# A change to a kernel

A Trainium2 kernel in raw Bass. Each change is traced through the code before it is run; then its result is given, and at the end why.

## The inputs

From the reference program:

~~~python
kernel_name = 'mk_seq_postln_d2_jaxref_r8_37b009'
~~~

The reference program's inputs, by name, type and shape:

~~~text
L0_attn_x: float32 [2, 2048, 256]
L0_ffn_gate_W_packed: int32 [2048, 128]
L0_ffn_gate_scales: float32 [2048, 8]
L0_ffn_up_W_packed: int32 [2048, 128]
L0_ffn_up_scales: float32 [2048, 8]
L0_ffn_down_W_packed: int32 [256, 1024]
L0_ffn_down_scales: float32 [256, 64]
L1_attn_W_in: float32 [1156, 256]
L1_attn_W_conv: float32 [640, 1, 4]
L1_attn_b_conv: float32 [640]
L1_attn_dt_bias: float32 [4]
L1_attn_A_log: float32 [4]
L1_attn_D: float32 [4]
L1_attn_norm_w: float32 [512]
L1_attn_W_out: float32 [256, 512]
L1_ffn_w_gate: float32 [256, 1024]
L1_ffn_w_up: float32 [256, 1024]
L1_ffn_w_down: float32 [1024, 256]
~~~

## The kernel

This version passes the check below. Parts that the changes do not touch are left out, as marked.

~~~python
from contextlib import ExitStack
import concourse.bass as bass
from concourse import mybir
ALU = mybir.AluOpType
ACT = mybir.ActivationFunctionType
F32 = mybir.dt.float32
F32R = mybir.dt.float32r
BF16 = mybir.dt.bfloat16
I32 = mybir.dt.int32
AX_X = mybir.AxisListType.X
P = 128
BATCH, SEQ, H = 2, 2048, 256
T = BATCH * SEQ
TOK = 512
NT = TOK // P
GROUPS = T // TOK
GPB = GROUPS // BATCH
KT = H // P
# ... lines 19 to 27 left out
RANK = 4
MB = MLP1 // RANK // P
# ... lines 30 to 32 left out
RES = 4
W1_PIECE = 3 * KT * MLP1 // GROUPS
def exact3(pe, out, w_hi, w_lo, m_hi, m_lo, start, stop, **kw):
    pe.matmul(out, w_hi, m_lo, start=start, stop=False, **kw)
    pe.matmul(out, w_lo, m_hi, start=False, stop=False, **kw)
    return pe.matmul(out, w_hi, m_hi, start=False, stop=stop, **kw)
def build(nc, x_in, xt_in, codes, scales, w_in, conv_w, conv_b, dt_bias, a_log, d_skip, norm_w, w_out, w_mlp1, out):
    ctx = ExitStack()
    with ctx:
# ... lines 42 to 47 left out
        bank = [ctx.enter_context(nc.psum_tensor(f"bank{i}", [P, 512], F32)) for i in range(8)]
        ps_gate, ps_up, ps_down, ps_t = bank[0:2], bank[2:4], bank[4:6], bank[6:8]
# ... lines 50 to 53 left out
        def rows_of(half):
            return slice(half * D_STATE, (half + 1) * D_STATE)
# ... lines 56 to 59 left out
        def acs_lane(n):
            return lane_q if isinstance(n, int) and n == 0 else lane_p
        def z_lane(n, t):
            if isinstance(n, int) and n == 0:
                return (lane_p, lane_r, lane_r, lane_p)[t]
            return (lane_p, lane_p, lane_p, lane_q)[t]
        def seg_lane(t, more=True):
            return (lane_r, lane_p, lane_r if more else lane_q, lane_p if more else lane_q)[t]
# ... lines 68 to 73 stand in the diff
        ident = wide_i[:, P:2 * P]
        m_half = sb("m_half", [P, NT], F32)
        eps4 = sb("eps4", [P, NT], F32)
        upto = sb("upto", [P, P], F32)
        below = sb("below", [P, P], F32)
        below_r = sb("below_r", [P, P], F32R)
        ones = sb("ones", [P, D_STATE], F32)
        eps_rms = sb("eps_rms", [P, 1], F32)
# ... lines 82 to 84 left out
        a4 = sb("a4", [P, HEADS], F32)
        d4 = sb("d4", [P, HEADS], F32)
        nw = sb("nw", [P, HEADS], F32)
        tail = sb("tail", [P, BATCH, XB, TAPS - 1], F32)
        hfix = sb("hfix", [P, BATCH, XB, TAPS - 1], F32)
        hpart = sb("hpart", [P, 2, XB, TAPS - 1], F32)
        win_h = sb("win_h", [P, KT, D_IN], F32R)
        win_l = sb("win_l", [P, KT, D_IN], F32R)
# ... lines 93 to 98 stand in the diff
        st6 = sb("st6", [P, NT, 6], F32)
        mv = sb("mv", [P, NT, 2], F32)
        ve = sb("ve", [P, NT], F32)
        rstd = sb("rstd", [P, NT], F32)
        st6b = sb("st6b", [P, NT, 6], F32)
        mvb = sb("mvb", [P, NT, 2], F32)
        nmr = sb("nmr", [P, NT], F32)
        veb = sb("veb", [P, NT], F32)
# ... lines 107 to 136 left out
        xt_rows = xg[:, 0].rearrange("p t c -> p (t c)")
# ... lines 138 to 199 left out
        dh = ds("dh", [P, MB, RANK, TOK])
        dab = ds("dab", [P, MB, RANK, TOK])
        beats = ds("beats", [P, 6, TOK], BF16)
        rank = ds("rank", [P, RANK, TOK], BF16)
        dhh = ds("dhh", [P, MB, RANK, TOK], F32R)
        dhl = ds("dhl", [P, MB, RANK, TOK], F32R)
        res = ds("res", [P, RES, NT, H])
# ... lines 207 to 313 left out
        d_tl = sem("x3t_lo_ready")
# ... lines 315 to 321 left out
        d_sel = sem("kept_ready")
        d_hi = sem("kept_hi_ready")
        d_lo = sem("kept_lo_ready")
        d_down = sem("mlp1_down_done")
        d_y = sem("mlp1_sum_ready")
        d_ln = sem("ln4_stats")
        d_lnr = sem("ln4_rstd")
        d_out = sem("output_ready")
        d_st = sem("output_stored")
# ... lines 331 to 335 left out
        out_rows = out.rearrange("(g t p) c -> g p t c", p=P, t=NT)
# ... lines 337 to 347 left out
        FROM_1 = [s_y, c_xtk, c_gm, c_bw, c_yo, c_g1, c_ds, c_y3, c_ss, c_rr, c_yo2, d_y]
        FROM_16 = [s_x2st, d_st, *c_x3st]
        @block.sync
        def _(sp):
            def load_x(f):
                sp.dma_start(xall[:, f], x_rows[f]).then_inc(s_x[f], 16)
            def load_codes(j):
                u = j % 2
                if j > 1:
                    sp.wait_ge(s_wf, 2 * (j - 1))
                sp.dma_start(wq[:, u], codes[j]).then_inc(s_w[u], 16)
                sp.dma_start(sc[:, u], scales[j]).then_inc(s_w[u], 16)
            def load_front(g):
                if g > 0:
                    sp.wait_ge(s_xt_lo, g)
                sp.dma_start(xt_rows.rearrange("p (k n) -> p k n", k=KT), xt_cols[g]).then_inc(s_xg, 16)
            def store_x2(g):
                sp.wait_ge(s_x2, NT * (g + 1))
                sp.dma_start(x2_rows[g], xo[:]).then_inc(s_x2st, 16)
            for s_ in FROM_1:
                sp.sem_inc(s_, 1)
            for s_ in FROM_16:
                sp.sem_inc(s_, 16)
# ... lines 371 to 379 left out
            for dst, src in ((cw[:], conv_w), (cb[:], conv_b), (nw[:], norm_w), (dtb[:], dt_bias.broadcast_to([P, HEADS])),
                             (a4[:], a_log.broadcast_to([P, HEADS])), (d4[:], d_skip.broadcast_to([P, HEADS]))):
                sp.dma_start(dst, src).then_inc(c_small, 16)
# ... lines 383 to 387 left out
            sp.wait_ge(s_wlo, 2 * JOBS)
            sp.dma_start(win_raw[:], w_in).then_inc(c_wc_raw, 16)
            sp.dma_start(wo_raw[:], w_out).then_inc(c_wc_raw, 16)
# ... lines 391 to 393 left out
            sp.wait_ge(s_xt_lo, GROUPS)
            sp.wait_ge(s_x2st, 16 * (GROUPS - 2) + 16)
            for q in range(2):
                sp.dma_start(xg[:, q], x2_rows[q * GPB]).then_inc(c_xg[q], 16)
            store_x2(GROUPS - 2)
            sp.wait_ge(s_down, GROUPS)
            sp.dma_start(w1_raw[:], w_mlp1[0]).then_inc(c_w1r, 16)
            store_x2(GROUPS - 1)
            sp.wait_ge(s_x2st, 16 * GROUPS + 16)
            def store_x3(b, i, half, k):
                sp.wait_ge(c_x3, k + 2)
                sp.dma_start(x3_rows[b * GPB + i, :, 2 * half:2 * half + 2], y3[:, 2 * half:2 * half + 2]).then_inc(c_x3st[half], 16)
            def step(s, b, i, more):
                k = NT * s
                if more or b == 0:
                    sp.wait_ge(c_w1l, s + 1)
                    sp.dma_start(w1_raw[:], w_mlp1[s + 1]).then_inc(c_w1r, 16)
                if more:
                    sp.wait_ge(c_rest, s + 1)
                    sp.dma_start(xg[:, b], x2_rows[b * GPB + i + 1]).then_inc(c_xg[b], 16)
                elif b == 0:
                    for half in range(2):
                        sp.wait_ge(c_x3st[half], 16 * s + 16)
                    sp.wait_ge(c_rest, s + 1)
                    sp.dma_start(xg[:, 0], x3_rows[0]).then_inc(d_x, 16)
                store_x3(b, i, 0, k)
                store_x3(b, i, 1, k + 2)
            with sp.Fori(0, GPB - 1) as i:
                step(2 * i, 0, i, True)
                step(2 * i + 1, 1, i, True)
            step(GROUPS - 2, 0, GPB - 1, False)
            step(GROUPS - 1, 1, GPB - 1, False)
            for half in range(2):
                sp.wait_ge(c_x3st[half], 16 * GROUPS + 16)
            def load_x3(g):
# ... lines 429 to 434 stand in the diff
            load_x3(1)
            with sp.Fori(2, GROUPS) as g:
# ... lines 437 to 444 stand in the diff
            pool.memset(m_half[:], -0.5).then_inc(s_const, 1)
            pool.memset(eps4[:], EPS).then_inc(s_const, 1)
            pool.memset(eps_rms[:], EPS * D_INNER).then_inc(s_const, 1)
            pool.memset(upto[:], 1.0).then_inc(s_const, 1)
            pool.memset(below[:], 1.0).then_inc(s_const, 1)
            pool.memset(ones[:], 1.0).then_inc(s_const, 1)
            pool.wait_ge(s_const, 7)
            pool.affine_select(out=ident, in_=ident, compare_op=ALU.not_equal, fill=1.0, base=0,
# ... lines 453 to 459 left out
            def weights_lo(j):
                if j == JOBS // 2:
                    pool.wait_ge(s_xs_free, GROUPS)
                for nib in range(2):
                    pool.wait_ge(s_whi, 2 * j + nib + 1)
                    pool.tensor_tensor(w0_lo(j)[:, nib], wf[:, nib], w0_hi(j)[:, nib].bitcast(F32),
                                       ALU.subtract).then_inc(s_wlo, 1)
            def inv_std(f, mv_, ve_, r_, s_in, s_out):
                pool.wait_ge(s_in, 2 * NT * (f + 1))
                pool.tensor_tensor(ve_[:], mv_[:, :, 1], eps4[:], ALU.add).then_inc(s_out, 1)
                pool.wait_ge(s_out, 2 * f + 1)
                pool.tensor_tensor(r_[:], ve_[:], m_half[:], ALU.pow).then_inc(s_out, 1)
            weights_lo(0)
            inv_std(0, mv, ve, rstd, s_ln1, s_ln1r)
            for j in range(1, 8):
                weights_lo(j)
            inv_std(1, mv, ve, rstd, s_ln1, s_ln1r)
# ... lines 477 to 480 left out
            for k in range(HEADS):
                pool.tensor_scalar(wo_raw[:, k], wo_raw[:, k], nw[:, k:k + 1], float(D_INNER) ** 0.5, ALU.mult,
                                   ALU.mult).then_inc(c_wcs, 1)
# ... lines 484 to 487 left out
            pool.tensor_tensor(win_l[:], win_raw[:], win_h[:].bitcast(F32), ALU.subtract).then_inc(c_wch, 1)
            pool.tensor_tensor(wo_l[:], wo_raw[:], wo_h[:].bitcast(F32), ALU.subtract).then_inc(c_wch, 1)
            with pool.Fori(1, GROUPS - 1) as g:
                inv_std(g - 1, mvb, veb, rstdb, s_ln2, s_ln2r)
                inv_std(g + 1, mv, ve, rstd, s_ln1, s_ln1r)
            inv_std(GROUPS - 2, mvb, veb, rstdb, s_ln2, s_ln2r)
            def halo_terms(n, b):
                if not isinstance(n, int) or n > 1:
                    pool.wait_ge(c_xin, XB * (n - 1))
                weight = [cw[:, :, tap:tap + 1].broadcast_to([P, XB, TAPS - 1 - tap]) for tap in range(TAPS - 1)]
                pool.tensor_tensor(hfix[:, b], tail[:, b], weight[0], ALU.mult).then_inc(c_fix, 1)
                pool.tensor_tensor(hpart[:, 0, :, 0:2], tail[:, b, :, 1:3], weight[1], ALU.mult).then_inc(c_fix, 1)
                pool.tensor_tensor(hpart[:, 1, :, 0:1], tail[:, b, :, 2:3], weight[2], ALU.mult).then_inc(c_fix, 1)
                pool.wait_ge(c_fix, FIX * n + 2)
                pool.tensor_tensor(hfix[:, b, :, 0:2], hfix[:, b, :, 0:2], hpart[:, 0, :, 0:2], ALU.add).then_inc(c_fix, 1)
                pool.wait_ge(c_fix, FIX * n + 4)
                pool.tensor_tensor(hfix[:, b, :, 0:1], hfix[:, b, :, 0:1], hpart[:, 1, :, 0:1], ALU.add).then_inc(c_fix, 1)
# ... lines 505 to 507 left out
            inv_std(GROUPS - 1, mvb, veb, rstdb, s_ln2, s_ln2r)
            def rates_split(n):
                pool.wait_ge(c_dtc, DT_STEPS * (n + 1))
                pool.wait_ge(c_seg, NT * n)
                pool.tensor_tensor(adt_h[:], adt[:], ones[:, 0:NT * HEADS].rearrange("p (t h) -> p t h", h=HEADS),
                                   ALU.mult).then_inc(c_ahl, 1)
                pool.wait_ge(c_ahl, 2 * n + 1)
                pool.tensor_tensor(adt_l[:], adt[:], adt_h[:].bitcast(F32), ALU.subtract).then_inc(c_ahl, 1)
                pool.wait_ge(c_ahl, 2 * n + 2)
            def masked_decay(n, t):
                mask = upto[:].unsqueeze(1).broadcast_to([P, HEADS, P])
                pool.tensor_tensor(au_h[:, t], mask, adt_h[:, t].bitcast(F32).unsqueeze(2).broadcast_to([P, HEADS, P]),
                                   ALU.mult).then_inc(c_au, 1)
                pool.tensor_tensor(au_l[:, t], mask, adt_l[:, t].unsqueeze(2).broadcast_to([P, HEADS, P]),
                                   ALU.mult).then_inc(c_au, 1)
            def inv_std_chunk(k, c):
                pool.wait_ge(c_ln3, 2 * k + 2)
                pool.tensor_tensor(ve[:, c:c + 1], mv[:, c, 1:2], eps4[:, 0:1], ALU.add).then_inc(c_ln3r, 1)
                pool.wait_ge(c_ln3r, 4 * k + 1)
                pool.tensor_tensor(rstd[:, c:c + 1], ve[:, c:c + 1], m_half[:, 0:1], ALU.pow).then_inc(c_ln3r, 1)
                pool.tensor_tensor(nmr[:, c:c + 1], wide_i[:, 0:1], mv[:, c, 0:1], ALU.subtract).then_inc(c_ln3r, 1)
                pool.wait_ge(c_ln3r, 4 * k + 3)
                pool.tensor_tensor(nmr[:, c:c + 1], nmr[:, c:c + 1], rstd[:, c:c + 1], ALU.mult).then_inc(c_ln3r, 1)
            def inv_rms(k, u):
                pool.wait_ge(c_ss, k + 1 + 1)
                pool.wait_ge(c_y3, (k if isinstance(k, int) and k == 0 else k - 1) + 1)
                pool.tensor_tensor(rr[:, u:u + 1], ss[:, u:u + 1], eps_rms[:], ALU.add).then_inc(c_rr, 1)
                pool.wait_ge(c_rr, 2 * k + 1 + 1)
                pool.tensor_tensor(rr[:, u:u + 1], rr[:, u:u + 1], m_half[:, 0:1], ALU.pow).then_inc(c_rr, 1)
            def x_skip(k, u):
                pool.wait_ge(c_xtk, k + 1 + 1)
                if not isinstance(k, int) or k > 0:
                    pool.wait_ge(c_g1, k)
                pool.tensor_tensor(xd[:, u], xtk[:, u], d4[:].unsqueeze(2).broadcast_to([P, HEADS, P]),
                                   ALU.mult).then_inc(c_xd, 1)
            def y_off_skip(k, u):
                pool.wait_ge(c_yo, k + 1 + 1)
                pool.wait_ge(c_xd, k + 1)
                pool.tensor_tensor(xd[:, u], yo[:, u], xd[:, u], ALU.add).then_inc(c_yo2, 1)
            def gate_rows(k, u, c):
                pool.wait_ge(c_g1, k + 1 + 1)
                pool.wait_ge(c_zs, k + 1)
                pool.tensor_tensor(gg[:, u], gg[:, u], zs[:, c], ALU.mult).then_inc(c_g, 1)
            def mlp1_low(s):
                pool.wait_ge(c_w1h, s + 1)
                pool.tensor_tensor(w1_l[:, s], w1_raw[:], w1_h[:, s].bitcast(F32), ALU.subtract).then_inc(c_w1l, 1)
            def step(s, b, i, nxt):
                k = NT * s
                before = not isinstance(s, int) or s > 0
# ... lines 557 to 597 left out
            last = NT * GROUPS - 1
            inv_rms(last, 1)
            inv_std_chunk(last - 1, NT - 2)
            inv_std_chunk(last, NT - 1)
            pool.wait_ge(c_x3, NT * GROUPS)
            def unit(m, mb):
                for r in range(RANK):
                    pool.wait_ge(d_hi, RANK * m + r + 1)
                    pool.tensor_tensor(dhl[:, mb, r], dab[:, mb, r], dhh[:, mb, r].bitcast(F32),
                                       ALU.subtract).then_inc(d_lo, 1)
            for m in range(3):
                unit(m, m % MB)
            with pool.Fori(2, GROUPS) as g:
                inv_std(g - 2, mv, ve, rstd, d_ln, d_lnr)
# ... lines 612 to 619 stand in the diff
                return act.activation(dst, src, ACT.Copy)
            def weights_hi(j):
                if j == JOBS // 2:
                    act.wait_ge(s_xs_free, GROUPS)
                for nib in range(2):
                    act.wait_ge(s_wf, 2 * j + nib + 1)
                    copy(w0_hi(j)[:, nib], wf[:, nib]).then_inc(s_whi, 1)
            def xs_hi(f):
# ... lines 628 to 636 left out
            def softmax_hi(b):
                act.wait_ge(s_smt, b + 1)
                copy(soft_wt[:, b, 0], ps_t[1][:]).then_inc(s_swh, 1)
            def x_hi(f):
                act.wait_ge(s_xg, 16 * (f + 1))
                if not isinstance(f, int) or f > 0:
                    act.wait_ge(s_ctx, NT * f)
                copy(xt_h[:].rearrange("p k n -> p (k n)"), xt_rows).then_inc(s_xt_hi, 1)
            def a_hi(f, k):
                act.wait_ge(s_at_t, KT * f + k + 1)
                if not isinstance(f, int) or f > 0:
                    act.wait_ge(s_up, NB0 * f)
                copy(at_h[:, k], ps_t[k][:]).then_inc(s_at_hi, 1)
# ... lines 650 to 659 left out
            def group(g, more):
                for n in range(NB0):
                    gelu(g, n)
                    if isinstance(g, int) and g == 0 and n - 1 in DEQUANT_AT:
                        weights_hi(DEQUANT_AT[n - 1])
                    if isinstance(g, int) and g == 1 and n == 2:
# ... lines 666 to 715 left out
            def z_silu(n, t):
                act.wait_ge(c_zp, NT * n + t + 1)
                if not isinstance(n, int) or n > 0:
# ... lines 719 to 736 left out
            def segment_exp(n, t, more=True):
                if not isinstance(n, int) or n > 0:
# ... lines 739 to 745 left out
            def ln3_apply(k, c):
                act.wait_ge(c_ln3r, 4 * k + 4)
                act.activation(y3[:, c], y3[:, c], ACT.Identity, bias=nmr[:, c:c + 1],
                               scale=rstd[:, c:c + 1]).then_inc(c_x3, 1)
# ... lines 750 to 756 left out
            def x_token_major(k, u):
                act.wait_ge(c_tr, k + 1)
                if not isinstance(k, int) or k > 1:
                    act.wait_ge(c_xd, k - 1)
                copy(xtk[:, u].rearrange("p h d -> p (h d)"), ps_x[:]).then_inc(c_xtk, 1)
            def x_times_dt(n, b, k, c, u):
                act.wait_ge(c_tr, k + 1)
                act.wait_ge(c_dtc, DT_STEPS * n + 10)
                if not isinstance(k, int) or k > 1:
# ... lines 766 to 779 left out
            def keep_rest(s, b, k):
                act.wait_ge(c_y3, k + 2 + 1)
                copy(rest[:], xg[:, b, 2:]).then_inc(c_rest, 1)
# ... lines 783 to 785 left out
            def step(s, b, i, nxt):
                k = NT * s
                before = not isinstance(s, int) or s > 0
# ... lines 789 to 883 left out
            def silu1(m, r, gate, place):
                act.wait_ge(d_gate, RANK * m + r + 1)
# ... lines 886 to 890 left out
            def keep_x3(g):
                act.wait_ge(d_x, 16 * (g + 1))
                copy(res[:, g & RES - 1], xg[:, 0]).then_inc(d_res, 1)
            def x3_hi(g):
                if not isinstance(g, int) or g > 0:
                    act.wait_ge(d_up, MB * RANK * g)
                for k in range(KT):
                    act.wait_ge(d_t, KT * g + k + 1)
                    copy(xt_h[:, k], ps_t[k][:]).then_inc(d_th, 1)
            def kept_hi(m, mb, r):
                act.wait_ge(d_sel, RANK * m + r + 1)
                copy(dhh[:, mb, r], dab[:, mb, r]).then_inc(d_hi, 1)
            def unit(m, mb, g, back, old, front=None):
                for r in range(RANK):
                    silu1(m, r, ps_gate[r % 2], r % 2)
                    if front is not None and r == RANK - 1:
                        x3_hi(front)
                    if back and r > 1:
                        kept_hi(m - 1, 1 - mb, 2 * r - 4)
                        kept_hi(m - 1, 1 - mb, 2 * r - 3)
                    act.wait_ge(d_mul, RANK * m + r + 1)
                    if old:
                        act.wait_ge(d_lo, RANK * (m - 2) + r + 1)
                    act.activation(dab[:, mb, r], dh[:, mb, r], ACT.Abs).then_inc(d_abs, 1)
                    if mb == 0 and r == 0:
                        keep_x3(g)
            def group(g, last=False):
                old = not isinstance(g, int) or g > 0
                unit(MB * g, 0, g, old, old)
                unit(MB * g + 1, 1, g, True, old, None if last else g + 1)
            act.wait_ge(c_x3, NT * GROUPS)
            for r in range(RANK):
                act.wait_ge(d_mul, r + 1)
                act.activation(dab[:, 0, r], dh[:, 0, r], ACT.Abs).then_inc(d_abs, 1)
            keep_x3(0)
            unit(1, 1, 0, True, False, 1)
            group(1)
            with act.Fori(2, GROUPS - 1) as g:
                group(g)
            group(GROUPS - 1, last=True)
            for r in range(RANK):
                kept_hi(MB * GROUPS - 1, 1, r)
        @block.vector
        def _(dve):
            def dequant(j):
                u = j % 2
                dve.wait_ge(s_w[u], 32 * (j // 2 + 1))
                if j > 0:
                    dve.wait_ge(s_wf, 2 * j)
                for nib in range(2):
                    dve.tensor_scalar(mag[:, nib], wq[:, u], 28 - 4 * nib, 6, ALU.logical_shift_left,
# ... lines 942 to 945 left out
                for nib in range(2):
                    if j > 0:
                        dve.wait_ge(s_wlo, 2 * (j - 1) + nib + 1)
                    dve.scalar_tensor_tensor(wf[:, nib], mag[:, nib].bitcast(F32), 2.0 ** 126, sc[:, u],
                                             ALU.mult, ALU.mult).then_inc(s_wf, 1)
            dve.wait_ge(s_const, 11)
            def xs_low(f):
                dve.wait_ge(s_xs_hi, f + 1)
                u = f % 2
                dve.tensor_tensor(xs[:, u, :, H:2 * H], xall[:, f], xs[:, u, :, 0:H].bitcast(F32),
                                  ALU.subtract).then_inc(s_xs_lo, 1)
# ... lines 957 to 960 left out
            def softmax_scale(b):
# ... lines 962 to 964 left out
                for i in range(2):
                    w = dve.scalar_tensor_tensor(soft(b)[:, i], soft(b)[:, i], rinv[:, b, i:i + 1],
                                                 wide_i[:, P * (1 - i):P * (1 - i) + H], ALU.mult, ALU.add)
                w.then_inc(s_soft, 1)
            def softmax_lo(b):
                dve.wait_ge(s_swh, b + 1)
                dve.tensor_tensor(soft_wt[:, b, 1], ps_t[1][:], soft_wt[:, b, 0].bitcast(F32),
                                  ALU.subtract).then_inc(s_swl, 1)
            def lo_part(dst, src, hi):
                return dve.tensor_tensor(dst, src, hi.bitcast(F32), ALU.subtract)
# ... lines 975 to 978 left out
            def a_lo(f, k):
                dve.wait_ge(s_at_hi, KT * f + k + 1)
                lo_part(at_l[:, k], ps_t[k][:], at_h[:, k]).then_inc(s_at_lo, 1)
            def stats(f, src, st_, mv_, s_):
                for t in range(NT):
                    dve.bn_stats(st_[:, t], src[t]).then_inc(s_, 1)
                dve.wait_ge(s_, 2 * NT * f + NT)
                dve.sem_inc(s_seen, 1)
                for t in range(NT):
                    dve.bn_aggr(mv_[:, t], st_[:, t]).then_inc(s_, 1)
            ctx_tile = [ps_t[t // 2][:, t % 2 * H:t % 2 * H + H] for t in range(NT)]
            down_tile = [ps_down[t // 2][:, t % 2 * H:t % 2 * H + H] for t in range(NT)]
            def ln1_stats(f):
                dve.wait_ge(s_ctx, NT * (f + 1))
                stats(f, ctx_tile, st6, mv, s_ln1)
            def ln1_apply(f):
                dve.wait_ge(s_ln1r, 2 * (f + 1))
                if not isinstance(f, int) or f > 0:
                    dve.wait_ge(s_x1r, f)
                for t in range(NT):
                    dve.tensor_scalar(x1[:, t], ctx_tile[t], mv[:, t, 0:1], rstd[:, t:t + 1],
                                      ALU.subtract, ALU.mult).then_inc(s_x1, 1)
            def gated(g, n):
                dve.wait_ge(s_gelu, NB0 * g + n + 1)
                dve.wait_ge(s_up, NB0 * g + n + 1)
                dve.tensor_tensor(hb[:, n % 2], gl[:, n % 2], ps_up[n % 2][:], ALU.mult).then_inc(s_h, 1)
# ... lines 1005 to 1007 left out
            def add_x1(g):
                dve.wait_ge(s_down, g + 1)
                dve.wait_ge(s_x1r, g + 1)
                for t in range(NT):
                    dve.tensor_tensor(yb[:, t], down_tile[t], x1_res[:, t], ALU.add).then_inc(s_y, 1)
# ... lines 1013 to 1015 left out
            def ln2_apply(g):
                dve.wait_ge(s_ln2r, 2 * (g + 1))
                if isinstance(g, int) and g == 0:
                    dve.wait_ge(s_smt, BATCH)
                dve.wait_ge(s_x2st, 16 * g + 16)
                for t in range(NT):
                    dve.tensor_scalar(xo[:, t], yb[:, t], mvb[:, t, 0:1], rstdb[:, t:t + 1],
                                      ALU.subtract, ALU.mult).then_inc(s_x2, 1)
            def group(g, before, more):
                for n in range(NB0):
# ... lines 1026 to 1030 left out
                    if isinstance(g, int) and g == 0 and n in DEQUANT_AT:
                        dequant(DEQUANT_AT[n])
                    if isinstance(g, int) and g == 1 and n == 0:
                        softmax_scale(1)
                    if isinstance(g, int) and g == 1 and n == 2:
# ... lines 1036 to 1076 left out
            def conv(n, b, j, in_xc=False, in_early=False):
# ... lines 1078 to 1082 left out
                dve.tensor_tensor(sums[:, 0:TAPS - 1], sums[:, 0:TAPS - 1], hfix[:, b, j], ALU.add).then_inc(c_cv, 1)
                for tap in range(TAPS - 1):
                    late = TAPS - 1 - tap
                    dve.wait_ge(c_cv, TAPS * (XB * n + at) + tap + 1)
                    dve.scalar_tensor_tensor(sums[:, late:], src[:, 0:TOK - late], cw[:, j, tap:tap + 1], sums[:, late:],
                                             ALU.mult, ALU.add).then_inc(c_cv, 1)
# ... lines 1089 to 1092 left out
            def dt_bias_added(n):
                dve.wait_ge(c_dtt, n + 1)
                dt_done(n, 1, dve.tensor_tensor(d0[:], DT_LANE[:, 0:NT * P].rearrange("p (t h) -> p t h", h=P)[:, :, P - HEADS:],
                                                dtb[:].unsqueeze(1).broadcast_to([P, NT, HEADS]), ALU.add))
                dt_done(n, 2, dve.scalar_tensor_tensor(dax[:], d_flat, -1.0, d_flat, ALU.mult, ALU.min))
            def dt_one_plus(n):
                dve.wait_ge(c_dta, 2 * n + 1)
                dt_done(n, 3, dve.tensor_scalar(du[:], de[:], 1.0, None, ALU.add))
# ... lines 1101 to 1125 left out
            def add_out(s, b, k, c, u):
# ... lines 1127 to 1134 left out
                dve.scalar_tensor_tensor(y3[:, c], ps_g[:, 0:H], rr[:, u:u + 1], xg[:, b, c] if c < 2 else rest[:, c - 2],
                                         ALU.mult, ALU.add).then_inc(c_y3, 1)
            def rows_stats(k, c):
                dve.wait_ge(c_y3, k + 2)
                dve.bn_stats(st6[:, c], y3[:, c]).then_inc(c_ln3, 1)
                dve.wait_ge(c_ln3, 2 * k + 1)
                dve.sem_inc(s_seen, 1)
                dve.bn_aggr(mv[:, c], st6[:, c]).then_inc(c_ln3, 1)
            def cb_mask(k):
                dve.wait_ge(c_G, k + 1)
                dve.tensor_tensor(small[:, P:2 * P], small[:, P:2 * P], upto[:], ALU.mult).then_inc(c_gm, 1)
            def b_weighted(k, c, u):
                dve.wait_ge(c_G, k + 1)
                dve.wait_ge(c_e, k + 1)
                dve.tensor_tensor(bw[:, u], small[:, 0:D_STATE].unsqueeze(1).broadcast_to([P, HEADS, D_STATE]),
                                  ee[:, c, :, P - 1].unsqueeze(2).broadcast_to([P, HEADS, D_STATE]), ALU.mult).then_inc(c_bw, 1)
            def mixing(k, c, u):
                dve.wait_ge(c_gm, k + 1 + 1)
                dve.wait_ge(c_e, k + 1)
                dve.tensor_tensor(mm_[:, u], ee[:, c], small[:, P:2 * P].unsqueeze(1).broadcast_to([P, HEADS, P]),
                                  ALU.mult).then_inc(c_m, 1)
            def new_state(s, b, k, c):
# ... lines 1157 to 1159 left out
                for j in range(HEADS // 2):
                    st = dve.scalar_tensor_tensor(state[:, b, j], state[:, b, j], et[:, b, c, j:j + 1],
                                                  ps_ds[:, j * HEADDIM:(j + 1) * HEADDIM], ALU.mult, ALU.add)
                st.then_inc(c_st, 1)
            def y_sum(k, u):
                dve.wait_ge(c_y, k + 1)
                dve.wait_ge(c_yo2, k + 1 + 1)
                dve.tensor_tensor(gg[:, u], ps_y[:], xd[:, u].rearrange("p h d -> p (h d)"), ALU.add).then_inc(c_g1, 1)
            def x3_first_lo(j):
                dve.wait_ge(d_th, j + 1)
                lo_part(xt_l[:, j], bank[j][:], xt_h[:, j]).then_inc(d_tl, 1)
            def step(s, b, i, nxt):
                k = NT * s
                before = not isinstance(s, int) or s > 0
# ... lines 1174 to 1246 left out
            def gated1(m, mb, r, up):
                dve.wait_ge(d_silu, RANK * m + r + 1)
                dve.wait_ge(d_up, RANK * m + r + 1)
                dve.tensor_tensor(dh[:, mb, r], dg[:, r % 2], up[:], ALU.mult).then_inc(d_mul, 1)
            for_groups(step)(dve)
            last = NT * GROUPS - 1
            gated1(0, 0, RANK - 1, bank[1])
            g_lo(last, 1)
            add_out(GROUPS - 1, 1, last, NT - 1, 1)
            rows_stats(last, NT - 1)
            def x3_lo(g):
                for k in range(KT):
                    dve.wait_ge(d_th, KT * g + k + 1)
                    lo_part(xt_l[:, k], ps_t[k][:], xt_h[:, k]).then_inc(d_tl, 1)
            def compare(m, mb, i):
                one, to, count = PAIRS[i]
                dve.wait_ge(d_abs, RANK * (m + 1))
                dve.tensor_tensor(beats[:, to:to + count], dab[:, mb, one:one + 1].broadcast_to([P, count, TOK]),
                                  dab[:, mb, one + 1:], ALU.is_ge).then_inc(d_cmp, 1)
            def add_ranks(m):
                dve.wait_ge(d_cmp, len(PAIRS) * (m + 1))
                dve.tensor_tensor(rank[:, 0:2], beats[:, 1:4:2], beats[:, 2:5:2], ALU.add).then_inc(d_add, 1)
                dve.tensor_tensor(rank[:, 2:4], beats[:, 1:3], beats[:, 3:5], ALU.add).then_inc(d_add, 1)
                dve.wait_ge(d_add, RANK_STEPS * m + 1)
                dve.tensor_tensor(rank[:, 0], rank[:, 0], beats[:, 0], ALU.add).then_inc(d_add, 1)
                dve.tensor_tensor(rank[:, 1], rank[:, 1], beats[:, 0], ALU.subtract).then_inc(d_add, 1)
                dve.wait_ge(d_add, RANK_STEPS * m + 2)
                dve.tensor_tensor(rank[:, 2], beats[:, 5], rank[:, 2], ALU.subtract).then_inc(d_add, 1)
                dve.tensor_tensor(rank[:, 3], beats[:, 5], rank[:, 3], ALU.add).then_inc(d_add, 1)
            def keep(m, mb, r):
                dve.wait_ge(d_add, RANK_STEPS * m + 3 + r)
                value, op = KEEP[r]
                dve.scalar_tensor_tensor(dab[:, mb, r], rank[:, r], value, dh[:, mb, r], op, ALU.mult).then_inc(d_sel, 1)
            def sparsify(m, mb, part):
                if part == 0:
                    compare(m, mb, 0)
                if part == 1:
                    compare(m, mb, 1)
                    compare(m, mb, 2)
                if part == 2:
                    add_ranks(m)
                    keep(m, mb, 0)
                    keep(m, mb, 1)
                if part == 3:
                    keep(m, mb, 2)
                    keep(m, mb, 3)
            def add_x3(g):
                dve.wait_ge(d_down, g + 1)
                if isinstance(g, int) and g == 0:
                    for half in range(2):
                        dve.wait_ge(c_x3st[half], 16 * GROUPS + 16)
                else:
                    dve.wait_ge(d_st, 16 * g + 16)
                for t in range(NT):
                    dve.tensor_tensor(dy[:, t], down_tile[t], res[:, g & RES - 1, t], ALU.add).then_inc(d_y, 1)
            def out_stats(g):
                dve.wait_ge(d_y, NT * (g + 1) + 1)
                stats(g, [dy[:, t] for t in range(NT)], st6, mv, d_ln)
            def normalise(g):
                dve.wait_ge(d_lnr, 2 * (g + 1))
                for t in range(NT):
                    dve.tensor_scalar(dy[:, t], dy[:, t], mv[:, t, 0:1], rstd[:, t:t + 1], ALU.subtract,
                                      ALU.mult).then_inc(d_out, 1)
            def unit(m, mb, back, done=None, front=None):
                for r in range(RANK):
                    if done is not None:
                        if r == 0:
                            add_x3(done)
                        if r == 1:
                            out_stats(done)
                        if r == 3:
                            normalise(done)
                    if back:
                        sparsify(m - 1, 1 - mb, r)
                    gated1(m, mb, r, ps_up[r % 2])
                    if front is not None and r == RANK - 1:
                        x3_lo(front)
            unit(1, 1, True, front=1)
            unit(2, 0, True)
            unit(3, 1, True, front=2)
            with dve.Fori(2, GROUPS - 1) as g:
                unit(MB * g, 0, True, done=g - 2)
# ... lines 1329 to 1342 stand in the diff
            def scores(f):
                b, u = f // GPB, f % 2
                pe.wait_ge(s_xs_lo, f + 1)
                for t in range(NT):
                    for i in range(2):
                        mm = exact3(pe, scores_of(b)[:, i * H:(i + 1) * H], xs[:, u, t, i * P:i * P + P],
                                    xs[:, u, t, H + i * P:H + i * P + P], xs[:, u, t, 0:H], xs[:, u, t, H:2 * H],
                                    start=f % GPB == 0 and t == 0 and i == 0, stop=f % GPB == GPB - 1 and t == NT - 1,
                                    skip_group_check=True)
# ... lines 1352 to 1355 left out
            def softmax_transpose(b):
                pe.wait_ge(s_soft, b + 1)
                for k in range(KT):
                    for i in range(2):
                        mm = pe.transpose(ps_t[1][:, k * H + i * P:k * H + i * P + P], soft(b)[:, i, k * P:k * P + P], ident)
                mm.then_inc(s_smt, 1)
            ctx_tile = [ps_t[t // 2][:, t % 2 * H:t % 2 * H + H] for t in range(NT)]
            down_tile = [ps_down[t // 2][:, t % 2 * H:t % 2 * H + H] for t in range(NT)]
            def context(f, b):
                pe.wait_ge(s_xt_lo, f + 1)
                pe.wait_ge(s_swl, b + 1)
                if not isinstance(f, int) or f > 0:
                    pe.wait_ge(s_at_lo, KT * f)
                for t in range(NT):
                    for k in range(KT):
                        mm = exact3(pe, ctx_tile[t], xt_h[:, k, t * P:t * P + P], xt_l[:, k, t * P:t * P + P],
# ... lines 1372 to 1374 left out
            def x1_transpose(f):
                pe.wait_ge(s_x1, NT * (f + 1))
                for k in range(KT):
                    for t in range(NT):
                        mm = pe.transpose(ps_t[k][:, t * P:t * P + P],
                                          x1[:, t].rearrange("p (m k) -> p k m", k=KT)[:, k], ident)
                    mm.then_inc(s_at_t, 1)
            def gate_or_up(ps, which, g, n):
                piece, col = 3 * (n // 4) + which, n % 4 * P
                if isinstance(g, int) and g == 0 and n % 4 == 0:
                    pe.wait_ge(s_wlo, 2 * piece + 2)
                if isinstance(g, int) and g == 0 and which == 0 and n < 2:
                    pe.wait_ge(s_exp, 2 * n + 2)
                for k in range(KT):
                    if which == 0 and n == 0:
                        pe.wait_ge(s_at_lo, KT * g + k + 1)
                    mm = exact3(pe, ps[n % 2][:], w0_hi(piece)[:, k, col:col + P], w0_lo(piece)[:, k, col:col + P],
                                at_h[:, k], at_l[:, k], start=k == 0, stop=k == KT - 1)
                return mm
            def down(g, n):
# ... lines 1395 to 1398 left out
                if isinstance(g, int) and g == 0 and n % 4 == 0:
                    pe.wait_ge(s_wlo, 2 * piece + 2)
                for t in range(NT):
                    mm = exact3(pe, down_tile[t], hh[:, n % 2, t * P:t * P + P], hl[:, n % 2, t * P:t * P + P],
# ... lines 1403 to 1406 left out
            def group(g, before, more, b=0):
                for n in range(NB0):
                    if n > 1:
                        down(g, n - 2)
                    elif before:
# ... lines 1412 to 1414 left out
                    if isinstance(g, int) and g == 1 and n == 1:
# ... lines 1416 to 1445 left out
            def x2_transpose(n, b, i, place, between=None):
                pe.wait_ge(c_xg[b], 16 * (i + 1))
                for k in range(KT):
# ... lines 1449 to 1452 left out
                    for t in range(NT):
                        mm = pe.transpose(place(k)[:, t * P:(t + 1) * P], xg[:, b, t, k * P:(k + 1) * P], ident)
                    mm.then_inc(c_t, 1)
            def in_proj(n, j, place):
                cols = slice(D_INNER + j * P, D_INNER + (j + 1) * P)
                for k in range(KT):
                    mm = exact3(pe, place[:], win_h[:, k, cols], win_l[:, k, cols], xt_h[:, k], xt_l[:, k],
                                start=k == 0, stop=k == KT - 1)
                mm.then_inc(c_xbc, 1)
            def tok_proj(ps, t, cols):
                for k in range(KT):
                    mm = exact3(pe, ps, xt_h[:, k, t * P:(t + 1) * P], xt_l[:, k, t * P:(t + 1) * P],
                                win_h[:, k, cols], win_l[:, k, cols], start=k == 0, stop=k == KT - 1)
                return mm
            def z_proj(n, t):
                if isinstance(n, int) and n == 0:
# ... lines 1469 to 1472 left out
                elif t == 0:
                    pe.wait_ge(c_e, NT * n)
                elif t == 3:
# ... lines 1476 to 1478 left out
                tok_proj(z_lane(n, t)[:], t, slice(0, D_INNER)).then_inc(c_zp, 1)
            def decay_sums(n):
                if isinstance(n, int) and n == 0:
# ... lines 1482 to 1487 left out
                for half in range(2):
                    mm = pe.matmul(acs_lane(n)[rows_of(half), 16:24], ones[:], adt[:, :, 2 * half:2 * half + 2], start=True, stop=True)
                mm.then_inc(c_acs, 1)
            def segment_sums(n, t, more=True):
                if t == 0 and isinstance(n, int) and n == 0:
                    pe.wait_ge(c_zs, 3)
                elif t == 0:
                    pe.wait_ge(c_cv, TAPS * XB * (n + 1))
                elif t == 1:
                    pe.wait_ge(c_ea, 2 * (n + 1))
                elif t == 2 and more:
                    pe.wait_ge(c_e, NT * n + 1)
                elif t == 2:
                    pe.wait_ge(c_zs, NT * (n + 1))
                elif more:
# ... lines 1503 to 1545 left out
            def out_proj(k, u):
                pe.wait_ge(c_gtl, k + 1)
                for h in range(HEADS):
                    mm = exact3(pe, ps_g[:, 0:H], gt_h[:, u, h], gt_l[:, u, h], wo_h[:, h], wo_l[:, h],
# ... lines 1550 to 1552 left out
            def x3_transpose(g, place):
                pe.wait_ge(d_x, 16 * (g + 1))
                pe.wait_ge(d_tl, KT * g)
                for k in range(KT):
                    for t in range(NT):
                        mm = pe.transpose(place[k][:, t * P:(t + 1) * P], xg[:, 0, t, k * P:(k + 1) * P], ident)
                    mm.then_inc(d_t, 1)
            def gate_and_up(m, mb, r, g, gate, up):
                for which, ps, s_ in ((0, gate, d_gate), (1, up, d_up)):
                    for k in range(KT):
                        if which == 0 and mb == 0 and r == 0:
                            pe.wait_ge(d_tl, KT * g + k + 1)
                        at = ((which * MB + mb) * RANK + r) * KT * P + k * P
                        mm = exact3(pe, ps[:], w1h[:, at:at + P], w1l[:, at:at + P], xt_h[:, k], xt_l[:, k],
# ... lines 1567 to 1574 left out
            def scores_cb(k, b, c):
                cols = slice(c * P, (c + 1) * P)
# ... lines 1577 to 1582 left out
            def y_off(k, b, c):
                cols = slice(c * P, (c + 1) * P)
# ... lines 1585 to 1588 left out
                for half, c_rows in ((0, ct[:, b, cols]), (1, bc[rows_of(1), b, cols])):
                    mm = pe.matmul(yoff_of[half], c_rows, state[rows_of(half), b].rearrange("p h d -> p (h d)"),
                                   start=True, stop=True)
                mm.then_inc(c_yoff, 1)
            def state_add(k, u):
# ... lines 1594 to 1596 left out
                for j in range(HEADS // 2):
                    for half in range(2):
                        mm = pe.matmul(ps_ds[rows_of(half), j * HEADDIM:(j + 1) * HEADDIM], bw[:, u, 2 * half + j],
                                       xsd[:, u, 2 * half + j], start=True, stop=True)
# ... lines 1601 to 1613 left out
            def step(s, b, i, nxt):
                k = NT * s
                before = not isinstance(s, int) or s > 0
# ... lines 1617 to 1703 left out
            z_proj(0, 2)
            z_proj(0, 3)
            segment_sums(0, 0)
            decay_sums(0)
            pe.wait_ge(s_y, NT * GROUPS + 1)
            pe.wait_ge(c_silu, HEADS)
            x_token_major(0, 0, 0)
            for_groups(step)(pe)
# ... lines 1712 to 1728 stand in the diff
                    gate_and_up(m, mb, r, g, ps_gate[r % 2], ps_up[r % 2])
                    if m_is_1 and r == RANK - 1:
                        pe.wait_ge(c_y3, NT * GROUPS + 1)
# ... lines 1732 to 1752 stand in the diff
_INS = ["x", "xt", "codes", "scales", "w_in", "conv_w", "conv_b", "dt_bias", "a_log", "d_skip", "norm_w", "w_out",
        "w_mlp1"]
def layout(i):
    import numpy as np
    def by_block(a):
        return a.reshape(a.shape[0], 8, P, 2).transpose(0, 1, 3, 2).reshape(a.shape[0], 4, 512)
    g, u = (by_block(i[f"L0_ffn_{n}_W_packed"].T) for n in ("gate", "up"))
    gs, us = (by_block(i[f"L0_ffn_{n}_scales"].T) for n in ("gate", "up"))
    d = i["L0_ffn_down_W_packed"].T.reshape(4, 2, P, H).transpose(2, 0, 1, 3).reshape(P, 4, 512)
    ds = i["L0_ffn_down_scales"].T.reshape(4, 2, 8, H).transpose(2, 0, 1, 3).reshape(8, 4, 512)
    return {
# ... lines 1764 to 1775 left out
        "w_mlp1": np.concatenate(
            [i[f"L1_ffn_w_{n}"].reshape(KT, P, MB, P, RANK).transpose(1, 2, 4, 0, 3).reshape(P, -1) for n in ("gate", "up")]
            + [i["L1_ffn_w_down"].reshape(MB, P, RANK, H).transpose(1, 0, 2, 3).reshape(P, -1)], 1)
# ... lines 1779 to 1795 left out
~~~

## The check

Each version is built for the chip and then run in the instruction-level simulator with its race detector on. The run must end, and the outputs must be finite and agree with the reference within bounds. A version can fail by a data race, a semaphore race, a deadlock, NaN or inf, wrong values, a read of memory that it has not written, or a refusal by the build. The simulator fills memory that was never written with NaN and refuses most reads of bytes that still belong to an earlier tile.

## Change 1, to the kernel above

~~~diff
--- before.py
+++ after.py
@@ -68,6 +68,7 @@
         def turn(n, j):
             return j if isinstance(n, int) and n == 0 else (j + 1) % XB
         X2_AT, XBC_AT = 6, 9
+        last_tile = [ps_t[t // 2][:, t % 2 * H:t % 2 * H + H] for t in range(NT)]
         def early(i):
             return ps_t[i % 2]
         wide_i = sb("wide_i", [P, 3 * P], F32)
@@ -93,6 +94,7 @@
         wo_h = sb("wo_h", [P, HEADS, H], F32R)
         wo_l = sb("wo_l", [P, HEADS, H], F32R)
         xg = sb("xg", [P, 2, NT, H], F32)
+        dy_last = xg[:, 1]
         xt_h = sb("xt_h", [P, KT, TOK], F32R)
         xt_l = sb("xt_l", [P, KT, TOK], F32R)
         xo = y3 = dy = sb("rows_out", [P, NT, H], F32)
@@ -429,6 +431,10 @@
                 sp.wait_ge(d_t, KT * g)
                 sp.wait_ge(d_res, g)
                 sp.dma_start(xg[:, 0], x3_rows[g]).then_inc(d_x, 16)
+            def store_last(half):
+                two = slice(2 * half, 2 * half + 2)
+                sp.wait_ge(d_out, NT * (GROUPS - 1) + 2 * half + 2)
+                sp.dma_start(out_rows[GROUPS - 1][:, two], dy_last[:, two]).then_inc(d_st, 16)
             def store_out(g):
                 sp.wait_ge(d_out, NT * (g + 1))
                 sp.dma_start(out_rows[g], dy[:]).then_inc(d_st, 16)
@@ -437,8 +443,9 @@
                 load_x3(g)
                 store_out(g - 2)
             store_out(GROUPS - 2)
-            store_out(GROUPS - 1)
-            sp.wait_ge(d_st, 16 * GROUPS + 16)
+            store_last(0)
+            store_last(1)
+            sp.wait_ge(d_st, 16 * (GROUPS + 1) + 16)
         @block.gpsimd
         def _(pool):
             pool.memset(wide_i[:], 0.0).then_inc(s_const, 1)
@@ -612,8 +619,13 @@
                 unit(MB * g - 1, 1)
                 unit(MB * g, 0)
             unit(MB * GROUPS - 1, 1)
-            for g in (GROUPS - 2, GROUPS - 1):
-                inv_std(g, mv, ve, rstd, d_ln, d_lnr)
+            inv_std(GROUPS - 2, mv, ve, rstd, d_ln, d_lnr)
+            for half in range(2):
+                two = slice(2 * half, 2 * half + 2)
+                pool.wait_ge(d_ln, 2 * NT * (GROUPS - 1) + NT * (half + 1))
+                pool.tensor_tensor(ve[:, two], mv[:, two, 1], eps4[:, two], ALU.add).then_inc(d_lnr, 1)
+                pool.wait_ge(d_lnr, 2 * (GROUPS - 1) + 2 * half + 1)
+                pool.tensor_tensor(rstd[:, two], ve[:, two], m_half[:, two], ALU.pow).then_inc(d_lnr, 1)
         @block.scalar
         def _(act):
             def copy(dst, src):
@@ -1329,14 +1341,31 @@
                 unit(MB * g + 1, 1, True, front=g + 1)
             unit(MB * GROUPS - 2, 0, True, done=GROUPS - 3)
             unit(MB * GROUPS - 1, 1, True)
-            add_x3(GROUPS - 2)
             for r in range(RANK):
                 sparsify(MB * GROUPS - 1, 1, r)
+            add_x3(GROUPS - 2)
             out_stats(GROUPS - 2)
             normalise(GROUPS - 2)
-            add_x3(GROUPS - 1)
-            out_stats(GROUPS - 1)
-            normalise(GROUPS - 1)
+            def sum_and_stats(half):
+                two = range(2 * half, 2 * half + 2)
+                dve.wait_ge(d_down, GROUPS + half)
+                for t in two:
+                    dve.tensor_tensor(dy_last[:, t], last_tile[t], res[:, GROUPS - 1 & RES - 1, t], ALU.add).then_inc(d_y, 1)
+                dve.wait_ge(d_y, NT * (GROUPS - 1) + 2 * half + 2 + 1)
+                for t in two:
+                    dve.bn_stats(st6[:, t], dy_last[:, t]).then_inc(d_ln, 1)
+                dve.wait_ge(d_ln, 2 * NT * (GROUPS - 1) + NT * half + 2)
+                for t in two:
+                    dve.bn_aggr(mv[:, t], st6[:, t]).then_inc(d_ln, 1)
+            def normalise_last(half):
+                dve.wait_ge(d_lnr, 2 * (GROUPS - 1) + 2 * half + 2)
+                for t in range(2 * half, 2 * half + 2):
+                    dve.tensor_scalar(dy_last[:, t], dy_last[:, t], mv[:, t, 0:1], rstd[:, t:t + 1], ALU.subtract,
+                                      ALU.mult).then_inc(d_out, 1)
+            for half in range(2):
+                sum_and_stats(half)
+            for half in range(2):
+                normalise_last(half)
         @block.tensor
         def _(pe):
             pe.wait_ge(s_const, 11)
@@ -1712,17 +1741,22 @@
             g_transpose(NT * GROUPS - 1, 1)
             out_proj(NT * GROUPS - 1, 1)
             def down1(m, mb, r, g):
+                last = isinstance(g, int) and g == GROUPS - 1
                 pe.wait_ge(d_lo, RANK * m + r + 1)
-                if mb == 0 and r == 0:
+                if last and mb == 0 and r == 0:
+                    pe.wait_ge(d_tl, KT * GROUPS)
+                elif mb == 0 and r == 0:
                     pe.wait_ge(d_y, NT * g + 1)
                 at = 2 * KT * MLP1 + (mb * RANK + r) * H
                 for t in range(NT):
-                    mm = exact3(pe, down_tile[t], dhh[:, mb, r, t * P:(t + 1) * P], dhl[:, mb, r, t * P:(t + 1) * P],
+                    if last and mb == MB - 1 and r == RANK - 1 and t == 2:
+                        mm.then_inc(d_down, 1)
+                    mm = exact3(pe, (last_tile if last else down_tile)[t], dhh[:, mb, r, t * P:(t + 1) * P], dhl[:, mb, r, t * P:(t + 1) * P],
                                 w1h[:, at:at + H], w1l[:, at:at + H], start=mb == 0 and r == 0 and t % 2 == 0,
                                 stop=mb == MB - 1 and r == RANK - 1, skip_group_check=True)
                 if mb == MB - 1 and r == RANK - 1:
                     mm.then_inc(d_down, 1)
-            def unit(m, mb, g, downs=True, front=None):
+            def unit(m, mb, g, downs=range(RANK), front=None):
                 m_is_1 = isinstance(m, int) and m == 1
                 for r in range(RANK):
                     pe.wait_ge(d_mul, RANK if m_is_1 and r == 0 else RANK * m + r - 1)
@@ -1732,21 +1766,25 @@
                         pe.wait_ge(c_st, NT * GROUPS + 1)
                     if front is not None and r == (RANK - 1 if m_is_1 else 1):
                         x3_transpose(front, ps_t)
-                    if downs:
+                    if r in downs:
                         down1(m - 2, mb, r, g - 1)
             pe.wait_ge(c_bw, NT * GROUPS + 1)
             pe.wait_ge(c_yo, NT * GROUPS + 1)
             pe.wait_ge(c_xtk, NT * GROUPS + 1)
-            unit(1, 1, 0, downs=False, front=1)
+            unit(1, 1, 0, downs=(), front=1)
             pe.wait_ge(c_w1l, GROUPS)
             pe.wait_ge(c_g1, NT * GROUPS + 1)
-            for m in range(MB, 2 * MB):
-                unit(m, m % MB, m // MB, downs=m >= MB, front=m // MB + 1 if m % MB else None)
+            for r in range(RANK - 1):
+                down1(0, 0, r, 0)
+            unit(2, 0, 1, downs=(RANK - 1,))
+            unit(3, 1, 1, front=2)
             with pe.Fori(2, GROUPS - 1) as g:
                 unit(MB * g, 0, g)
                 unit(MB * g + 1, 1, g, front=g + 1)
             unit(MB * GROUPS - 2, 0, GROUPS - 1)
-            unit(MB * GROUPS - 1, 1, GROUPS - 1)
+            unit(MB * GROUPS - 1, 1, GROUPS - 1, downs=())
+            for r in range(RANK):
+                down1(MB * GROUPS - 3, 1, r, GROUPS - 2)
             for m in range(MB * GROUPS - 2, MB * GROUPS):
                 for r in range(RANK):
                     down1(m, m % MB, r, GROUPS - 1)
~~~

### Trace

1. Hunks in order.
   - Names: `last_tile` is four [P,256] views of `ps_t` (banks 6 and 7); `dy_last = xg[:, 1]`.
   - Sync: `store_last(half)` stores two row tiles each; the last wait on `d_st` rises by 16.
   - Pool: the last `inv_std` is split in two halves over `ve`, `rstd`, `mv`, `d_ln`, `d_lnr`.
   - Vector: `sparsify(15)` moves ahead of `add_x3(6)`; the last group uses `sum_and_stats` and `normalise_last`.
   - PE `down1`: for g = 7 the output is `last_tile`, the opening wait is on `d_tl`, and an extra `d_down` follows t = 1.
   - PE schedule: `downs` becomes a set of r; three `down1(0,0,r,0)` move before unit 2; the four `down1(13,1,r,6)` move from inside unit 15 to after it.
   Constants: GROUPS = 8, NT = 4, KT = 2, RANK = 4, MB = 2 (units 0 to 15).

2. Are the store counts right? `d_st` starts at 16 from `FROM_16`. Groups 0 to 6 add 112 and the two halves add 32, giving 160. The final wait is 16*9+16 = 160. `d_out` is 28 after `normalise(6)`, then 30 and 32; the waits ask 30 and 32. These agree.

3. Are the Pool and Vector counts of the last group right? `d_ln` is 56 after group 6. Half 0 adds two stats (58, the wait is 56+0+2) and two aggregates (60, Pool's wait 56+4). Half 1 waits 62 and Pool waits 64. `d_lnr` is 14 after `inv_std(6)`; Pool waits 15 and reaches 16, then waits 17 and reaches 18. Vector waits 16 and 18. `d_y` starts at 1, is 29 after group 6, then 31 and 33; the waits are 31 and 33. Pool's write of `rstd[:, 0:2]` follows `d_ln` at 60, which the Vector queue reaches only after `normalise(6)` read the old `rstd`. All close.

4. Does `last_tile` collide with older users of banks 6 and 7? The last transpose into `ps_t` is `x3_transpose(7, ps_t)` in unit 13. Its readers are `x3_hi(7)` and then `x3_lo(7)`, whose two `d_tl` increments bring the count to 16. `pe.wait_ge(d_tl, KT * GROUPS)` is 16, and `x3_lo` itself waits on `d_th`, so ScalarE's reads are covered too. That closes it.

5. Are accumulation bits right there? t = 0 starts bank 6 with `start`, t = 1 finds clear bits in the same bank and overwrites; t = 2 and 3 do the same in bank 7. This matches the Trainium skill's PSUM page, where a first matmul clears the whole bank's bits and a later group may rely on that. Every later r accumulates with no other start in the bank.

6. Can Vector read bank 6 while PE writes bank 7? At m = 15, r = 3, the increment is attached to the last matmul of t = 1, so `d_down` goes 7 to 8 when bank 6 is final, and 9 after t = 3. `sum_and_stats` waits 8 and 9. The halves are separate banks, so no collision arises.

7. Is `dy_last` free? `xg[:, 1]` was last read by the sequence layer's last group: `add_out`, `keep_rest` and the PE transposes. Loads after that go only to `xg[:, 0]`. The `res` index is `7 & 3` = 3, the slot of `keep_x3(7)`. No conflict appears.

8. Does moving `down1(0,0,0..2,0)` ahead of unit 2 deadlock? It needs `d_lo` at 3. That needs `kept_hi(0,0,0..2)` in ScalarE's unit 1 (r = 2 and 3), which needs `d_sel` from Vector's unit 1 and `d_gate` of unit 1. `x3_hi(1)` between them needs `d_up` at 8 and the transposes of PE's unit 1. None needs PE's unit 2. The waits on `c_w1l` and `c_g1` still stand before it.

9. The removed pairing at the tail: who orders the reuse of `dhh[:, 1]` and `dhl[:, 1]`? Writers: `copy(dhh[:, mb, r], dab[:, mb, r]).then_inc(d_hi, 1)` on ScalarE, whose only wait is `act.wait_ge(d_sel, RANK * m + r + 1)`, and Pool's `dhl` subtract, whose wait is on `d_hi`. Readers: PE `down1` of both, and Pool's subtract of `dhh`. Unit 15 writes the slot that unit 13 filled, so `kept_hi(15,1,r)` must follow `down1(13,1,r,6)`.

10. Middle trip, m = 8: `kept_hi(8, 0, ...)` runs in ScalarE's unit 9 after `silu1(9, 2)`, hence after `d_gate` of unit 9. PE issued `down1(6, 0, ...)` in unit 8, before that gate matmul, and the skill's TensorE page says matmuls complete in program order. So `d_gate` covers the old reads.

11. Tail before the change: `kept_hi(15,1,r)` has no unit 16 gate to follow. Its cover was Vector: `add_x3(6)` waited `d_down` at 7, raised by the last matmul of `down1(13,1,3,6)`, and only then did `sparsify(15)` raise `d_sel` to 61 and beyond. That was the ordering edge.

12. Tail after the change: `sparsify(15)` comes before `add_x3(6)`. Is there another path from `down1(13)` to `d_sel` at 61? `compare` waits `d_abs` at 64, from ScalarE's unit 15, which waits `d_mul` at 64 and `d_lo` of unit 13. `gated1(15,1,3)` waits `d_silu` and `d_up` at 64. PE raises `d_up` to 64 in `gate_and_up(15,...,3)`, and now all four `down1(13,1,r,6)` are issued after that. Vector's previous `d_down` wait is `add_x3(5)`, at 6. `add_ranks` and `keep` wait only on Vector's own counters. So nothing orders the reads after anything the writer saw.

13. The reverse order? `down1(13,1,r,6)` waits `d_lo` at 53 to 56, reached by Pool's unit 13 long before. It does not wait for unit 15. PE's reads of `dhh[:, 1, r]` and `dhl[:, 1, r]` are therefore concurrent with ScalarE's and Pool's writes. PE may well run first in time, having little to wait for, but no semaphore carries that.

14. Could it deadlock instead? PE's tail needs `d_lo` to 64 from the chain of step 12, which needs only PE's unit 15. Nothing cycles, so the run would go on.

15. Weighing: counts, banks, bits and the new buffer close. Moving `sparsify(15)` above the `d_down` wait, together with moving `down1(13)` behind unit 15, strips the only edge protecting `dhh[:, 1]` and `dhl[:, 1]`. The missing edge exists on every schedule, so a race report is expected first; wrong values in group 6 would be only a possible consequence.

Verdict before the run: it fails with a data race (chance of passing: 4 in 100).

### Result

The version failed with a data race.

~~~text
RaceCondition: Single-core race (core 0)
WRITE(dhh) without proper synchronization with prior op READ(dhh) which is PE instruction #6675, but this WRITE is only synchronized with PE instructions through #6672.
Prior Instruction I-10203 :  PE Matmult out=[dt.float32@bank4_set:[[512, 128], [1, 256]]] in=[dt.float32r@w1_h_set+5120:[[6144, 128], [1, 256]], dt.float32r@dhh_set+2048:[[4096, 128], [1, 128]]] start_tensor_calc=False stop_tensor_calc=False tile_size=(128, 128) tile_position=(0, 0) 
Current Instruction I-2829 : ACT Activation wait:S[kept_ready]>=61 out=[dt.float32r@dhh_set+2048:[[4096, 128], [1, 512]]] in=[dt.float32@dab_set+2048:[[4096, 128], [1, 512]], 0, 1, 0] func=ActivationFunctionType.Copy  update:S[kept_hi_ready]++1
~~~

## Trying a fix

Step 12 found it: `kept_ready>=61` is `kept_hi(15, 1, 0)`, its ACT write at `dhh_set+2048` is `dhh[:, 1, 0]`, and PE #6675 is a bank 4 matmul of `down1(13, 1, 0, 6)`. A wait on `d_down` before those copies supplies the edge, and `sparsify(15)` may stay early.

~~~diff
--- before.py
+++ after.py
@@ -941,4 +941,5 @@
                 group(g)
             group(GROUPS - 1, last=True)
+            act.wait_ge(d_down, GROUPS - 1)
             for r in range(RANK):
                 kept_hi(MB * GROUPS - 1, 1, r)
~~~

`d_down` reaches 7 with the last matmul of `down1(13, 1, 3, 6)`, so ScalarE's four writes follow all old reads; Pool's `dhl` writes follow through `d_hi`. No cycle appears: PE needs only `d_lo` at 56 and unit 15's gates, both served before the new wait. PE's later increments of `d_down` follow the counted ones. The remaining risk is a second fault in the new last-group code, which the first report stopped short of. Chance of passing: 88 in 100.

The patched version passed the check.

The pass confirms that the reported race is gone and that neither a deadlock nor a second fault was hidden behind it in the simulator; the patched version was not run on a chip. The patch cures the fault and keeps the new schedule. Its single wait is coarse: `kept_hi(15, 1, 0)` now waits for the reads of all four r, so that overlap is given up. The same wait before Vector's `sparsify(15)` would also order them.

## Why change 1 failed

The deciding rule is that unsynchronised engines need a semaphore between accesses to the same memory when one of them is a write; the Trainium skill's architecture page calls unsynced access a real hazard. Before the change, `add_x3(GROUPS - 2)` waited for `d_down` at 7 ahead of `sparsify(15)`, which put each `d_sel` of unit 15 behind the old reads. No version was run on a chip, so whether the accesses overlap in time there is not shown; harm depends on timing.

The trace in hindsight. The forecast before the run was right, and by the real cause. Steps 9, 11 and 12 decided it: step 9 holds, the path that step 11 names did exist, and the search of step 12 holds apart from its last sentence. The numbers 61, 64, 53 to 56, 160 and 33 hold when recounted. The sentence "So nothing orders the reads after anything the writer saw" in step 12 is worded backwards: the reads do follow unit 15's matmuls on PE, and what is missing is anything the writer saw that comes after the reads. Step 15's "the only edge", and step 11 where it presents the `d_down` path as the sole cover, are right for r = 3 alone. Before the change PE issued `down1(13, 1, r, 6)` for r = 0 to 2 ahead of `gate_and_up(15, 1, 3, ...)`, and ScalarE's `silu1` of unit 15 waits for `d_gate` at 64 before the last `kept_hi` copies, so those reads had a second edge. Moving `down1(13)` behind unit 15 took that one away, and the reported pair, r = 0, needed both moves. The message settles the `dhh` pair of steps 12 and 13. The `dhl` pair was not reported, and the patched version orders it too, through `d_hi`. Its pass supports the closings of steps 2 to 8 and 14 in the simulator only. Step 12 did lean on left-out lines: the increments of `d_gate`, `d_up` and `d_silu` are not printed, and the left-out parts of `gate_and_up` and `silu1` were taken to add no other ordering; the message agrees with that.

To carry over. When a block holding a semaphore wait moves later on one engine, list every buffer reuse that the wait covered through other engines' semaphores. Do the same when reads move behind an instruction whose increment used to cover them. Here the `d_down` wait in `add_x3` guarded `dhh`, which that function never touches.
